# Moving part of the q/k feature-map work from GpSimd to VectorE, with the exponential ring's reuse wait adapted

A Trainium2 kernel in raw Bass, reviewed for correctness before it was run.

## The reference

~~~python
import numpy as np
import jax
import jax.numpy as jnp
def _softmax(x, axis=-1):
    return jax.nn.softmax(x, axis=axis)
def _gelu(x):
    return jax.nn.gelu(x, approximate=True)
def _silu(x):
    return jax.nn.silu(x)
def _sigmoid(x):
    return jax.nn.sigmoid(x)
def _layernorm(x, axis=-1, eps=1e-05):
    m = jnp.mean(x, axis=axis, keepdims=True)
    v = jnp.var(x, axis=axis, keepdims=True)
    return (x - m) / jnp.sqrt(v + eps)
def _scatter_add(tgt, idx, src, axis=0):
    return tgt.at[idx].add(src)
def _segment_sum(src, seg, n):
    return jax.ops.segment_sum(src, seg, n)
kernel_name = 'mk_prb_d2_jaxref_r8_d3ea71'
def setup_inputs(seed: int=0):
    np.random.seed(seed)
    _w = jnp.asarray
    def _L0_attn_setup():
        import jax, jax.numpy as jnp
        import numpy as np
        NUM_HEADS = 16
        LN_EPS = 1e-05
        FEAT_EPS = 0.0001
        key = jax.random.key(seed)
        ks = jax.random.split(key, 4)
        B, L, D = (2, 256, 128)
        scale = 0.02
        return {'x': jax.random.normal(ks[0], (B, L, D), dtype=jnp.float32), 'Wqkv': jax.random.normal(ks[1], (3 * D, D), dtype=jnp.float32) * scale, 'bqkv': jnp.zeros((3 * D,), dtype=jnp.float32), 'Wout': jax.random.normal(ks[2], (D, D), dtype=jnp.float32) * scale, 'bout': jnp.zeros((D,), dtype=jnp.float32), 'gamma': jnp.ones((D,), dtype=jnp.float32), 'beta': jnp.zeros((D,), dtype=jnp.float32)}
    _L0_attn_in = _L0_attn_setup()
    def _L0_ffn_setup():
        import jax, jax.numpy as jnp
        import numpy as np
        H = 128
        F = 512
        E = 8
        TOP_K = 2
        B, S = (1, 256)
        key = jax.random.key(seed)
        k0, k1, k2, k3 = jax.random.split(key, 4)
        hidden_states = jax.random.normal(k0, (B, S, H), dtype=jnp.float32)
        gate_w = jax.random.normal(k1, (E, H), dtype=jnp.float32) * 0.02
        gate_up_w = jax.random.normal(k2, (E, 2 * F, H), dtype=jnp.float32) * 0.02
        down_w = jax.random.normal(k3, (E, H, F), dtype=jnp.float32) * 0.02
        return {'hidden_states': hidden_states, 'gate_w': gate_w, 'gate_up_w': gate_up_w, 'down_w': down_w}
    _L0_ffn_in = _L0_ffn_setup()
    def _L1_attn_setup():
        import jax, jax.numpy as jnp
        import numpy as np
        from jax import lax
        L, B, S, D, H = (2, 8, 256, 128, 128)
        LOG_H0 = float(np.log(0.5))
        def _log_g(x):
            return jnp.where(x >= 0, jnp.log(jnp.where(x >= 0, x + 0.5, 1.0)), -jax.nn.softplus(-x))
        def _mingru_layer(x, Wz, bz, Wh, bh):
            k = jnp.einsum('bsd,hd->bsh', x, Wz) + bz
            log_z = -jax.nn.softplus(-k)
            log_coeffs = -jax.nn.softplus(k)
            pre_h = jnp.einsum('bsd,hd->bsh', x, Wh) + bh
            log_values = log_z + _log_g(pre_h)
            Bq = x.shape[0]
            log_coeffs = jnp.pad(log_coeffs, ((0, 0), (1, 0), (0, 0)))
            log_values = jnp.concatenate([jnp.full((Bq, 1, log_values.shape[-1]), LOG_H0, dtype=log_values.dtype), log_values], axis=1)
            a_star = jnp.cumsum(log_coeffs, axis=1)
            log_h = a_star + lax.cumlogsumexp(log_values - a_star, axis=1)
            return jnp.exp(log_h)[:, 1:]
        key = jax.random.key(seed)
        ks = jax.random.split(key, 5)
        stdv = 1.0 / np.sqrt(D)
        u = lambda k, shp: jax.random.uniform(k, shp, jnp.float32, -stdv, stdv)
        return {'x': jax.random.normal(ks[0], (B, S, D), jnp.float32), 'Wz': u(ks[1], (L, H, D)), 'bz': u(ks[2], (L, H)), 'Wh': u(ks[3], (L, H, D)), 'bh': u(ks[4], (L, H))}
    _L1_attn_in = _L1_attn_setup()
    def _L1_ffn_setup():
        import jax, jax.numpy as jnp
        import numpy as np
        EPS = 1e-12
        def _l2norm(v):
            n = jnp.sqrt(jnp.sum(v * v, axis=-1, keepdims=True))
            return v / jnp.maximum(n, EPS)
        key = jax.random.key(seed)
        ks = jax.random.split(key, 6)
        B, S, D, F, E = (2, 256, 128, 512, 8)
        std = 0.02
        return {'x': jax.random.normal(ks[0], (B, S, D), jnp.float32), 'Wp': jax.random.normal(ks[1], (D, D), jnp.float32) * (1.0 / np.sqrt(D)), 'sim_matrix': jax.random.normal(ks[2], (E, D), jnp.float32) * std, 'temperature': jnp.asarray(1.0, jnp.float32), 'W1': jax.random.normal(ks[3], (E, D, F), jnp.float32) * (1.0 / np.sqrt(D)), 'b1': jnp.zeros((E, F), jnp.float32), 'W2': jax.random.normal(ks[4], (E, F, D), jnp.float32) * (1.0 / np.sqrt(F)), 'b2': jnp.zeros((E, D), jnp.float32)}
    _L1_ffn_in = _L1_ffn_setup()
    _d = {'L0_attn_x': _L0_attn_in['x'], 'L0_attn_Wqkv': _L0_attn_in['Wqkv'], 'L0_attn_bqkv': _L0_attn_in['bqkv'], 'L0_attn_Wout': _L0_attn_in['Wout'], 'L0_attn_bout': _L0_attn_in['bout'], 'L0_attn_gamma': _L0_attn_in['gamma'], 'L0_attn_beta': _L0_attn_in['beta'], 'L0_ffn_gate_w': _L0_ffn_in['gate_w'], 'L0_ffn_gate_up_w': _L0_ffn_in['gate_up_w'], 'L0_ffn_down_w': _L0_ffn_in['down_w'], 'L1_attn_Wz': _L1_attn_in['Wz'], 'L1_attn_bz': _L1_attn_in['bz'], 'L1_attn_Wh': _L1_attn_in['Wh'], 'L1_attn_bh': _L1_attn_in['bh'], 'L1_ffn_Wp': _L1_ffn_in['Wp'], 'L1_ffn_sim_matrix': _L1_ffn_in['sim_matrix'], 'L1_ffn_temperature': _L1_ffn_in['temperature'], 'L1_ffn_W1': _L1_ffn_in['W1'], 'L1_ffn_b1': _L1_ffn_in['b1'], 'L1_ffn_W2': _L1_ffn_in['W2'], 'L1_ffn_b2': _L1_ffn_in['b2']}
    _x0 = _d['L0_attn_x']
    _d['L0_attn_x'] = jax.random.normal(jax.random.fold_in(jax.random.key(seed), 1), (8, 512, 128), dtype=_x0.dtype)
    del _x0
    return _d
def reference(L0_attn_x, L0_attn_Wqkv, L0_attn_bqkv, L0_attn_Wout, L0_attn_bout, L0_attn_gamma, L0_attn_beta, L0_ffn_gate_w, L0_ffn_gate_up_w, L0_ffn_down_w, L1_attn_Wz, L1_attn_bz, L1_attn_Wh, L1_attn_bh, L1_ffn_Wp, L1_ffn_sim_matrix, L1_ffn_temperature, L1_ffn_W1, L1_ffn_b1, L1_ffn_W2, L1_ffn_b2):
    def _L0_attn_ref(x, Wqkv, bqkv, Wout, bout, gamma, beta):
        import jax, jax.numpy as jnp
        import numpy as np
        NUM_HEADS = 16
        LN_EPS = 1e-05
        FEAT_EPS = 0.0001
        B, L, D = x.shape
        H = NUM_HEADS
        E = D // H
        qkv = x @ Wqkv.T + bqkv
        q, k, v = jnp.split(qkv, 3, axis=-1)
        q = q.reshape(B, L, H, E)
        k = k.reshape(B, L, H, E)
        v = v.reshape(B, L, H, E)
        q = (jax.nn.elu(q) + 1.0 + FEAT_EPS) / jnp.sqrt(jnp.asarray(E, q.dtype))
        k = jax.nn.elu(k) + 1.0 + FEAT_EPS
        kv = jnp.einsum('blhe,blhf->blhef', k, v)
        kv_cumsum = jnp.cumsum(kv, axis=1)
        k_cumsum = jnp.cumsum(k, axis=1)
        num = jnp.einsum('blhe,blhef->blhf', q, kv_cumsum)
        den = jnp.einsum('blhe,blhe->blh', q, k_cumsum)[..., None] + FEAT_EPS
        out = (num / den).reshape(B, L, D)
        out = out @ Wout.T + bout
        mu = jnp.mean(out, axis=-1, keepdims=True)
        var = jnp.var(out, axis=-1, keepdims=True)
        return (out - mu) / jnp.sqrt(var + LN_EPS) * gamma + beta
    def _L0_ffn_ref(hidden_states, gate_w, gate_up_w, down_w):
        import jax, jax.numpy as jnp
        import numpy as np
        H = 128
        F = 512
        E = 8
        TOP_K = 2
        B, S = (1, 256)
        b, s, h = hidden_states.shape
        x = hidden_states.reshape(-1, h)
        router_logits = x @ gate_w.T
        probs = jax.nn.softmax(router_logits.astype(jnp.float32), axis=-1)
        topw, sel = jax.lax.top_k(probs, TOP_K)
        topw = topw / jnp.sum(topw, axis=-1, keepdims=True)
        topw = topw.astype(x.dtype)
        combine = jnp.sum(jax.nn.one_hot(sel, E, dtype=x.dtype) * topw[..., None], axis=1)
        gu = jnp.einsum('th,efh->etf', x, gate_up_w)
        gate, up = (gu[..., :F], gu[..., F:])
        hact = up * jax.nn.gelu(gate, approximate=False)
        expert_out = jnp.einsum('etf,ehf->eth', hact, down_w)
        out = jnp.einsum('eth,te->th', expert_out, combine)
        return out.reshape(b, s, h)
    def _L1_attn_ref(x, Wz, bz, Wh, bh):
        import jax, jax.numpy as jnp
        import numpy as np
        from jax import lax
        L, B, S, D, H = (2, 8, 256, 128, 128)
        LOG_H0 = float(np.log(0.5))
        def _log_g(x):
            return jnp.where(x >= 0, jnp.log(jnp.where(x >= 0, x + 0.5, 1.0)), -jax.nn.softplus(-x))
        def _mingru_layer(x, Wz, bz, Wh, bh):
            k = jnp.einsum('bsd,hd->bsh', x, Wz) + bz
            log_z = -jax.nn.softplus(-k)
            log_coeffs = -jax.nn.softplus(k)
            pre_h = jnp.einsum('bsd,hd->bsh', x, Wh) + bh
            log_values = log_z + _log_g(pre_h)
            Bq = x.shape[0]
            log_coeffs = jnp.pad(log_coeffs, ((0, 0), (1, 0), (0, 0)))
            log_values = jnp.concatenate([jnp.full((Bq, 1, log_values.shape[-1]), LOG_H0, dtype=log_values.dtype), log_values], axis=1)
            a_star = jnp.cumsum(log_coeffs, axis=1)
            log_h = a_star + lax.cumlogsumexp(log_values - a_star, axis=1)
            return jnp.exp(log_h)[:, 1:]
        h = x
        for l in range(Wz.shape[0]):
            h = _mingru_layer(h, Wz[l], bz[l], Wh[l], bh[l])
        return h
    def _L1_ffn_ref(x, Wp, sim_matrix, temperature, W1, b1, W2, b2):
        import jax, jax.numpy as jnp
        import numpy as np
        EPS = 1e-12
        def _l2norm(v):
            n = jnp.sqrt(jnp.sum(v * v, axis=-1, keepdims=True))
            return v / jnp.maximum(n, EPS)
        E = sim_matrix.shape[0]
        top_k = 2
        proj = jnp.einsum('bsd,ed->bse', x, Wp)
        pn = _l2norm(proj)
        sn = _l2norm(sim_matrix)
        gate_scores = jnp.einsum('bsd,ed->bse', pn, sn) / temperature
        top_v, top_i = jax.lax.top_k(gate_scores, top_k)
        gate_probs = jax.nn.softmax(top_v, axis=-1)
        comb = jnp.sum(jax.nn.one_hot(top_i, E, dtype=x.dtype) * gate_probs[..., None], axis=-2)
        h = jax.nn.gelu(jnp.einsum('bsd,edf->ebsf', x, W1) + b1[:, None, None, :], approximate=False)
        eo = jnp.einsum('ebsf,efd->ebsd', h, W2) + b2[:, None, None, :]
        out = jnp.einsum('ebsd,bse->bsd', eo, comb)
        return out
    x = L0_attn_x
    xn = _layernorm(x, axis=-1)
    x = x + _L0_attn_ref(xn, L0_attn_Wqkv, L0_attn_bqkv, L0_attn_Wout, L0_attn_bout, L0_attn_gamma, L0_attn_beta) + _L0_ffn_ref(xn, L0_ffn_gate_w, L0_ffn_gate_up_w, L0_ffn_down_w)
    xn = _layernorm(x, axis=-1)
    x = x + _L1_attn_ref(xn, L1_attn_Wz, L1_attn_bz, L1_attn_Wh, L1_attn_bh) + _L1_ffn_ref(xn, L1_ffn_Wp, L1_ffn_sim_matrix, L1_ffn_temperature, L1_ffn_W1, L1_ffn_b1, L1_ffn_W2, L1_ffn_b2)
    return x
_drawn_inputs = setup_inputs
def setup_inputs(seed=0):
    import zlib
    import numpy as np
    out = dict(_drawn_inputs(seed))
    spreads = {'L0_attn_bqkv': (0.0, 0.1),
     'L0_attn_bout': (0.0, 0.1),
     'L0_attn_gamma': (1.0, 0.2),
     'L0_attn_beta': (0.0, 0.1),
     'L1_ffn_b1': (0.0, 0.284),
     'L1_ffn_b2': (0.0, 0.1)}
    factors = {'L0_ffn_gate_w': 3.692,
     'L0_ffn_gate_up_w': 3.408,
     'L0_ffn_down_w': 3.741,
     'L1_attn_Wz': 6.576,
     'L1_attn_bz': 64.0,
     'L1_attn_bh': 2.746}
    for name, (base, spread) in spreads.items():
        noise = np.random.default_rng([zlib.crc32(name.encode()), seed]).standard_normal(out[name].shape)
        drawn = base * np.exp(spread * noise) if base else spread * noise
        out[name] = jnp.asarray(drawn.astype(out[name].dtype))
    for name, factor in factors.items():
        out[name] = (out[name] * factor).astype(out[name].dtype)
    return out
~~~

## The kernel before

This version passed the check below.

Parts that the change does not touch are left out, as marked.

~~~python
import concourse.bass as bass
from concourse import mybir
from concourse.alu_op_type import AluOpType as ALU
from contextlib import ExitStack
P = 128
B, S, D = 8, 512, 128
NT = B * S // P
TPS = S // P
H, HE = 16, 8
E, F = 8, 512
FC = F // P
NBLK = 2 * NT + E
ROW = D + 2
TAG, WGT = D, D + 1
FEAT_EPS = 1e-4
LN_EPS = 1e-5
NORM_EPS = 1e-12
LOADS = 4
TPL = NT // LOADS
NXG, NXT, NYB = 8, 3, 4
NEXP = 8
BIG = 3.0e38
EARLY, SHARE = 3, 4
FEAT_POOL = 12
O_FROM = 8
ROUTE_STEPS = 60
class Chain:
    def __init__(self, engine, sem):
        self.engine, self.sem, self.n = engine, sem, 0
    def add(self, ins):
        ins.then_inc(self.sem, 1)
        self.n += 1
    def wait(self):
        self.engine.wait_ge(self.sem, self.n)
    def link(self, ins):
        self.add(ins)
        self.wait()
def after(engine, sem, n):
    if n > 0:
        engine.wait_ge(sem, n)
def build(nc, x_d, wqkv_d, bqkv_d, wout_d, bout_d, gamma_d, beta_d, gatew_d, gu_d, dw_d,
          wz_d, bz_d, wh_d, bh_d, wp_d, sim_d, temp_d, w1_d, b1_d, w2_d, b2_d, list0_d, list1_d, res_d, out_d):
    fp32, bf16 = mybir.dt.float32, mybir.dt.bfloat16
    i32, u32 = mybir.dt.int32, mybir.dt.uint32
    ACT = mybir.ActivationFunctionType
    AX = mybir.AxisListType
    ctx = ExitStack()
    with ctx:
        def sb(name, shape, dt=fp32):
            return ctx.enter_context(nc.sbuf_tensor(name, shape, dt))
        def sem(name):
            return ctx.enter_context(nc.semaphore(name))
        def sems(name, n=2):
            return [sem(f"{name}{k}") for k in range(n)]
        x = sb("x", [P, NT * D])
        xn = sb("xn", [P, NT * ROW])
        xnT = sb("xnT", [P, NT * P])
        attn_o = xnT
        gu = sb("gu", [P, E * 2 * F])
        dw = sb("dw", [P, E * FC * D])
        y = [gu[:, k * NT * D:(k + 1) * NT * D] for k in range(2)]
        big = sb("big", [P, 3 * NT * D])
        w1 = big[:, 0:E * F]
        w2 = big[:, E * F:2 * E * F]
        b1b = big[:, 2 * E * F:3 * E * F]
        b2b = sb("b2b", [P, E * D])
        scr = sb("scr", [P, 6144])
        qTb = sb("qTb", [P, 2 * S])
        tmp = sb("tmp", [P, 2048])
        ident = sb("ident", [P, P])
        ones = sb("ones", [P, NT * E])
        tri = sb("tri", [P, P])
        smask = sb("smask", [P, P + H])
        upper16 = sb("upper16", [P, P], bf16)
        ones16 = sb("ones16", [P, P], bf16)
        rev = sb("rev", [P, E])
        blk_start = sb("blk_start", [1, NBLK])
        wqkv = sb("wqkv", [P, 3 * D])
        wout = sb("wout", [P, D])
        gatew = sb("gatew", [P, E])
        wz = sb("wz", [P, 2 * D])
        wh = sb("wh", [P, 2 * D])
        wps = sb("wps", [P, D + E])
        wpT = sb("wpT", [P, D])
        bzh = sb("bzh", [P, 4])
        bzh2 = sb("bzh2", [P, 4])
        bqkvb = sb("bqkvb", [P, 3 * D])
        boutr = sb("boutr", [1, D])
        gammab = sb("gammab", [P, D])
        betab = sb("betab", [P, D])
        tempb = sb("tempb", [P, 1])
        rtemp = sb("rtemp", [P, 1])
        sim = sb("sim", [E, D])
        simn = sb("simn", [E, 4])
        simT = sb("simT", [P, E])
        state = sb("state", [P, (TPS - 1) * (P + H)])
        st = sb("st", [P, NT * 6])
        sto = sb("sto", [P, NBLK * E])
        ln = sb("ln", [P, 8 * NT])
        lg = sb("lg", [P, NT * E])
        rs = [sb(f"rs{k}", [P, NT]) for k in range(8)]
        r9 = sb("r9", [P, E + 1])
        r8 = [sb(f"r8_{k}", [P, E]) for k in range(5)]
        r8i = [sb(f"r8i_{k}", [P, E], i32) for k in range(2)]
        m16 = sb("m16", [P, NT * E], bf16)
        wgt = [sb(f"wgt{k}", [P, NT]) for k in range(2)]
        dst = [[sb(f"dst{l}_{k}", [P, NT], u32) for k in range(2)] for l in range(2)]
        bexf = sb("bexf", [1, NBLK])
        bex = [sb(f"bex{l}", [1, NBLK], i32) for l in range(2)]
        def part(a, at, size, n):
            return [a[:, at + k * size:at + (k + 1) * size] for k in range(n)]
        rt = part(tmp, 0, NT * E, 8)
        NEX = 4
        QKV_BANKS = (2, 6)
        ex = part(scr, 0, S, NEX)
        kvx = part(scr, 0, 1024, 2) + [tmp[:, 1024:2048]]
        pr = part(scr, 2048, 1024, 2)
        red = part(scr, 4096, S, 2)
        att = scr[:, 5120:5632]
        aT = scr[:, 5632:6144]
        kq = tmp[:, 0:S]
        dred, rden = part(lg, 0, TPS * H, 2)
        qT = part(qTb, 0, S, 2)
        stt = part(state, 0, P + H, TPS - 1)
        fa = part(scr, 0, F, 2)
        fh = part(scr, 1024, F, 2)
        hT = part(scr, 2048, F, 2)
        xg = part(scr, 3072, ROW, NXG)
        xgT = part(scr, 3072 + NXG * ROW, P, NXT)
        yb = part(scr, 3072 + NXG * ROW + NXT * P, D, NYB)
        sq = part(scr, 0, S, 2)
        ga, gz, gs, gh1, gh2 = (part(scr, 1024 * k, S, 2) for k in range(5))
        def col(a, k):
            return a.rearrange("p (t r) -> p t r", r=ROW)[:, :, k]
        NG = gu.shape[1] // ROW
        FILL = [(gu[:, 0:NG * ROW], 0, NG), (dw[:, 0:(NBLK - NG) * ROW], NG, NBLK - NG)]
        ps = ctx.enter_context(nc.psum_tensor("ps", [P, 8 * 512], fp32))
        bank = part(ps, 0, 512, 8)
        x_in = sems("x_in", LOADS)
        small_in, gu_in, dw_in, w2_in = sem("small_in"), sem("gu_in"), sem("dw_in"), sem("w2_in")
        list_filled = sems("list_filled")
        pool_step, dve_step = sem("pool_step"), sem("dve_step")
        consts_ready, fill_ready = sem("consts_ready"), sem("fill_ready")
        var_ready, sqrt_ready = sem("var_ready"), sem("sqrt_ready")
        rstd_ready = sem("rstd_ready")
        xn_dve, xn_act = sem("xn_dve"), sem("xn_act")
        xT_psum, xT_ready, scored = sem("xT_psum"), sem("xT_ready"), sem("scored")
        proj_psum, proj_ready, proj_read = sem("proj_psum"), sem("proj_ready"), sem("proj_read")
        gap_ready, gap_exp, picks_ready = sem("gap_ready"), sem("gap_exp"), sem("picks_ready")
        weights_ready = sem("weights_ready")
        ranks_psum, dest_ready, blocks_ready = sem("ranks_psum"), sem("dest_ready"), sem("blocks_ready")
        feat_max, feat_dve = sem("feat_max"), sem("feat_dve")
        norms_ready, sim_sq, sim_root = sem("norms_ready"), sem("sim_sq"), sem("sim_root")
        listed = sems("listed", 4)
        simn_ready, simT_psum, simT_ready = sem("simn_ready"), sem("simT_psum"), sem("simT_ready")
        qkv_psum, qkv_biased, feat_exp, feat_ready = sem("qkv_psum"), sem("qkv_biased"), sem("feat_exp"), sem("feat_ready")
        kvx_ready, kvx_pool = sem("kvx_ready"), sem("kvx_pool")
        tri_psum, ksum_psum, prod_ready = sem("tri_psum"), sem("ksum_psum"), sem("prod_ready")
        kq_ready, state_psum, state_ready = sem("kq_ready"), sem("state_psum"), sem("state_ready")
        inter_psum, sums_ready, att_ready = sem("inter_psum"), sem("sums_ready"), sem("att_ready")
        qT_psum, qT_ready, aT_psum, aT_ready = sem("qT_psum"), sem("qT_ready"), sem("aT_psum"), sem("aT_ready")
        o_psum, o_ready = sem("o_psum"), sem("o_ready")
        o_normed, attn_added = sem("o_normed"), sem("attn_added")
        xg_in = sems("xg_in", NXG)
        xgT_psum, xgT_ready = sem("xgT_psum"), sem("xgT_ready")
        gate_psum, up_psum, act_ready, pre_ready = sem("gate_psum"), sem("up_psum"), sem("act_ready"), sem("pre_ready")
        h_ready, hT_psum, hT_ready = sem("h_ready"), sem("hT_psum"), sem("hT_ready")
        y_psum, y_ready = sem("y_psum"), sem("y_ready")
        y_out = sems("y_out", NYB)
        y_in = [sems(f"y_in{l}_", LOADS) for l in range(2)]
        y_summed, x_added = sem("y_summed"), sem("x_added")
        gru_psum, gru_act, gru_scan = sem("gru_psum"), sem("gru_act"), sem("gru_scan")
        gruT_psum, gruT_added = sem("gruT_psum"), sem("gruT_added")
        out_ready, stored = sem("out_ready"), sem("stored")
        block = ctx.enter_context(nc.Block())
        SMALL = [(wqkv, wqkv_d), (wout, wout_d), (gatew, gatew_d), (wz, wz_d), (wh, wh_d), (wps[:, 0:D], wp_d),
                 (boutr, bout_d), (bzh[:, 0:2], bz_d), (bzh[:, 2:4], bh_d), (sim, sim_d)]
        BCAST = [(bqkvb, bqkv_d), (gammab, gamma_d), (betab, beta_d), (tempb, temp_d), (b2b, b2_d)]
        NSMALL = 16 * (len(SMALL) + len(BCAST))
# ... lines 180 to 193 left out
        def outer(engine, t):
            after(engine, tri_psum, t - 2)
            return engine.tensor_tensor(out=kvx[t % 3].rearrange("p (h f e) -> p h f e", h=H, f=HE),
                                        in0=heads(qkv(t, 2)).unsqueeze(3).to_broadcast([P, H, HE, HE]),
# ... lines 198 to 204 left out
        def _(sp):
# ... lines 206 to 231 left out
            def load_results(l):
# ... lines 233 to 235 left out
                if l == 0:
                    sp.wait_ge(y_psum, n)
                else:
                    sp.wait_ge(x_added, LOADS)
                for k in range(LOADS):
# ... lines 241 to 254 left out
        def _(pool):
# ... lines 256 to 299 left out
            def put_result(n):
                pool.wait_ge(y_ready, n + 1)
                pool.indirect_dma_start(res_d, bass.IndirectOffsetOnAxis(ap=xg[n % NXG][:, TAG:TAG + 1].bitcast(u32), axis=0),
                                        yb[n % NYB], None).then_inc(y_out[n % NYB], 16)
            for u in range(FEAT_POOL):
                qk = big[:, 2 * u * 3 * D:(2 * u + 2) * 3 * D].rearrange("p (t c) -> p t c", t=2)[:, :, 0:2 * D]
                pool.wait_ge(feat_max, u + 1)
                c.link(pool.tensor_scalar(ex[u % NEX], ex[u % NEX], 1.0, None, ALU.min))
                pool.tensor_tensor(out=qk, in0=ex[u % NEX].rearrange("p (t c) -> p t c", t=2), in1=qk, op=ALU.add)\
                    .then_inc(feat_ready, 1)
            pool.wait_ge(feat_ready, FEAT_POOL)
            pool.wait_ge(feat_dve, NT // 2 - FEAT_POOL)
            pool.wait_ge(blocks_ready, 1)
            for t in range(NT):
# ... lines 314 to 342 left out
        def _(pe):
# ... lines 344 to 348 left out
            def to_channels(l):
                for g in range(B + 1):
                    if g < B:
                        n = l * B + g
                        pe.wait_ge(xn_dve, (n + 1) * TPS // 2)
                        pe.wait_ge(xn_act, (n + 1) * TPS // 2)
                        after(pe, xT_ready, n - 1)
                        for j in range(TPS):
                            t = g * TPS + j
# ... lines 358 to 361 left out
            def to_qkv(u):
                after(pe, qkv_biased, u - 1)
                for k in range(2):
                    t = 2 * u + k
# ... lines 366 to 388 left out
            def running(t):
                pair = 2 * (t % 2)
                if by_pool(t):
                    pe.wait_ge(kvx_pool, outers(t))
                else:
                    pe.wait_ge(kvx_ready, outers(t))
                after(pe, prod_ready, t - 1)
                mm(bank[pair], tri[:], kvx[t % 3][:, 0:512], start=True, stop=True)
                mm(bank[pair + 1], tri[:], kvx[t % 3][:, 512:1024], start=True, stop=True).then_inc(tri_psum, 1)
            def ksums(t):
                if t % TPS == 0:
                    after(pe, kq_ready, t // TPS)
                mm(bank[6][:, cols(t % TPS)], tri[:], qkv(t, 1), start=True, stop=True).then_inc(ksum_psum, 1)
            def update(t):
                g, j = t // TPS, t % TPS
                after(pe, state_ready, g * (TPS - 1) + j)
                mm(bank[5][:, 0:P], qkv(t, 1), qkv(t, 2), start=(j == 0), stop=True, skip_group_check=True)
                mm(bank[5][:, P:P + H], qkv(t, 1), ones[:, 0:H], start=False, stop=True,
                   skip_group_check=True).then_inc(state_psum, 1)
            def across(g):
                pe.wait_ge(state_ready, (g + 1) * (TPS - 1))
                pe.wait_ge(qT_ready, g + 1)
                after(pe, sums_ready, g)
                for j in range(1, TPS):
                    lhs = qT[g % 2][:, cols(j)]
                    mm(bank[7][:, cols(j)], lhs, stt[j - 1][:, 0:P], start=True, stop=True)
                    ins = mm(bank[7][:, cols(j, H)], lhs, stt[j - 1][:, P:P + H], start=True, stop=True)
                ins.then_inc(inter_psum, 1)
            def xpose_out(g):
                pe.wait_ge(att_ready, g + 1)
                pe.wait_ge(qT_ready, g + 1)
                for j in range(TPS):
                    ins = xpose(bank[4][:, cols(j)], att[:, cols(j)], ident[:])
                ins.then_inc(aT_psum, 1)
            def project(g):
                pe.wait_ge(aT_ready, g + 1)
                for j in range(TPS):
                    mm(bank[4][:, cols(j)], ones[0:1, 0:P], boutr[:], start=True, stop=False)
                    ins = mm(bank[4][:, cols(j)], aT[:, cols(j)], wout[:], start=False, stop=True)
                ins.then_inc(o_psum, 1)
            def xpose_q(g):
                if g:
                    pe.wait_ge(o_ready, g)
                else:
                    pe.wait_ge(picks_ready, 1)
                for j in range(TPS):
                    ins = xpose(bank[4][:, cols(j)], qkv(g * TPS + j, 0), ident[:])
                ins.then_inc(qT_psum, 1)
            for g in range(B):
                t = g * TPS
                running(t)
                if g:
                    across(g - 1)
                else:
                    pe.wait_ge(dest_ready, 1)
                update(t)
                ksums(t)
                running(t + 1)
                update(t + 1)
                ksums(t + 1)
                if g:
                    xpose_out(g - 1)
                running(t + 2)
                update(t + 2)
                ksums(t + 2)
                if g:
                    project(g - 1)
                running(t + 3)
                xpose_q(g)
                ksums(t + 3)
            across(B - 1)
            def ffn(l):
                wa, wb, wid = (gu, dw[:], 2 * F) if l == 0 else (w1, w2, F)
                first = l * NBLK
                def load_xpose(n):
                    pe.wait_ge(xg_in[n % NXG], 16 * (n // NXG + 1))
                    after(pe, xgT_ready, n)
                    xpose(bank[6][:, cols(n % NXT)], xg[n % NXG][:, 0:D], ident[:]).then_inc(xgT_psum, 1)
                def expert(n):
                    return pe.value_load(bex[l][0:1, n - first:n - first + 1], min_val=0, max_val=E - 1)
                def up(n, e):
                    pe.wait_ge(xgT_ready, n + 1)
                    after(pe, pre_ready if l else act_ready, n - first - 1)
                    mm(bank[n % 2], xgT[n % NXT], wa[:, bass.ds(e * wid, F)], start=True, stop=True).then_inc(gate_psum, 1)
                    if l == 0:
                        after(pe, h_ready, n - 1)
                        mm(bank[2 + n % 2], xgT[n % NXT], wa[:, bass.ds(e * wid + F, F)], start=True, stop=True)\
                            .then_inc(up_psum, 1)
                def down(n, e):
                    pe.wait_ge(hT_ready, n + 1)
                    after(pe, y_ready, n)
                    for fc in range(FC):
                        ins = mm(bank[7][:, cols(n % 2)], hT[n % 2][:, cols(fc)],
                                 wb[:, bass.ds(e * FC * D + fc * D, D)], start=(fc == 0), stop=(fc == FC - 1))
                    ins.then_inc(y_psum, 1)
                def xpose_h(n):
                    pe.wait_ge(h_ready, n + 1)
                    after(pe, hT_ready, n)
                    for fc in range(FC):
                        ins = xpose(bank[5][:, cols(fc)], fh[n % 2][:, cols(fc)], ident[:])
                    ins.then_inc(hT_psum, 1)
                pe.wait_ge(blocks_ready, l + 1)
                load_xpose(first)
                load_xpose(first + 1)
                e = {0: expert(first)}
                for b in range(NBLK + 2):
                    n = first + b
                    if b < NBLK:
                        up(n, e[b])
                    if b + 2 < NBLK:
                        load_xpose(n + 2)
                    if l == 0 and b == 0:
                        xpose_out(B - 1)
                        pe.wait_ge(state_ready, B * (TPS - 1))
                    if l == 0 and b == 2:
                        pe.wait_ge(sums_ready, B)
                    if b >= 2:
                        down(n - 2, e.pop(b - 2))
                    if 1 <= b <= NBLK:
                        xpose_h(n - 1)
                    if l == 0 and b == 1:
                        project(B - 1)
                    if b + 1 < NBLK:
                        e[b + 1] = expert(n + 1)
            pe.wait_ge(gu_in, 16)
            pe.wait_ge(dw_in, 16)
            pe.wait_ge(kq_ready, B)
            ffn(0)
            for g in to_channels(1):
                pe.wait_ge(xT_ready, B + g + 1)
                after(pe, proj_ready, g - 1)
                for j in range(TPS):
                    at = (2 + 2 * (g % 2)) * 512 + j * 256
                    ins = mm(ps[:, at:at + D + E], xnT[:, cols(g * TPS + j)], wps[:], start=True, stop=True)
                ins.then_inc(proj_psum, 1)
            def gru(l, g):
                n = 2 * g + l if g else l
                s = l
                after(pe, gru_scan, order.index((l, g - 1)) + 1 if g else 0)
                if l:
                    pe.wait_ge(gru_scan, order.index((0, g)) + 1)
                rhs = xnT[:, cols(g, S)] if l == 0 else gh1[g % 2]
                mm(bank[2 * s], wz[:, cols(l)], rhs, start=True, stop=True)
                mm(bank[2 * s + 1], wh[:, cols(l)], rhs, start=True, stop=True).then_inc(gru_psum, 1)
            def gru_out(g):
                pe.wait_ge(gru_scan, order.index((1, g)) + 1)
                after(pe, gruT_added, g)
                for j in range(TPS):
                    ins = xpose(bank[7][:, cols(j)], gh2[g % 2][:, cols(j)], ident[:])
                ins.then_inc(gruT_psum, 1)
            gru(0, 0)
            ranks(1)
            gru(0, 1)
            for g in range(B):
                gru(1, g)
                if g + 2 < B:
                    gru(0, g + 2)
                gru_out(g)
            pe.wait_ge(w2_in, 16 * 3 * E)
            pe.wait_ge(gruT_added, B)
            pe.wait_ge(dest_ready, 2)
            ffn(1)
        @block.scalar
        def _(act):
            fn = nc.scalar.activation
            for to, src in SMALL:
                act.dma_start(to[:], src).then_inc(small_in, 16)
            for to, src in BCAST:
                act.dma_start(to[:], src.partition_broadcast(P)).then_inc(small_in, 16)
            def normalise(l, t):
                fn(xn[:, t * ROW:t * ROW + D], x[:, t * D:(t + 1) * D], ACT.Identity, bias=ln[:, 2 * NT + t:2 * NT + t + 1],
                   scale=ln[:, NT + t:NT + t + 1]).then_inc(xn_act, 1)
            def exponentials(u):
                act.wait_ge(qkv_biased, u + 1)
                after(act, feat_ready, u - NEX + 1)
                qk = big[:, 2 * u * 3 * D:(2 * u + 2) * 3 * D].rearrange("p (t c) -> p t c", t=2)[:, :, 0:2 * D]
                fn(ex[u % NEX].rearrange("p (t c) -> p t c", t=2), qk, ACT.Exp).then_inc(feat_exp, 1)
            LAG = 4
            def tokens(l):
                def root(k):
                    act.wait_ge(var_ready, (LOADS + 1) * l + k + 1)
                    c8 = slice(3 * NT + k * TPL, 3 * NT + (k + 1) * TPL)
                    d8 = slice(4 * NT + k * TPL, 4 * NT + (k + 1) * TPL)
                    fn(ln[:, d8], ln[:, c8], ACT.Sqrt).then_inc(sqrt_ready, 1)
                def normalise_group(k):
                    act.wait_ge(rstd_ready, (LOADS + 1) * l + k + 1)
                    for t in range(k * TPL + 1, (k + 1) * TPL, 2):
                        normalise(l, t)
                def evict_xT(g):
                    act.wait_ge(xT_psum, l * B + g + 1)
                    fn(xnT[:, g * S:(g + 1) * S], bank[g % 2], ACT.Copy).then_inc(xT_ready, 1)
                def evict_projection(g):
                    act.wait_ge(proj_psum, g + 1)
                    after(act, proj_read, g - 1)
                    at = (2 + 2 * (g % 2)) * 512
                    pj = ps[:, at:at + 1024].rearrange("p (j c) -> p j c", j=TPS)
                    fn(sq[g % 2].rearrange("p (j c) -> p j c", j=TPS), pj[:, :, 0:D], ACT.Square)
                    fn(lg[:, g * TPS * E:(g + 1) * TPS * E].rearrange("p (j e) -> p j e", j=TPS),
                       pj[:, :, D:D + E], ACT.Copy).then_inc(proj_ready, 1)
                def evict_sequence(g):
                    evict_xT(g)
                    if l == 0 and g >= LAG:
                        exponentials(g - LAG)
                    if l == 1 and g:
                        evict_projection(g - 1)
                root(0)
                root(1)
                if l:
                    for p in range(2):
                        act.wait_ge(listed[p], 16 * NT)
                for k in range(LOADS):
                    normalise_group(k)
                    if l == 0 and k == LOADS - 1:
                        act.wait_ge(sim_sq, 1)
                        fn(simn[:, 1:2], simn[:, 0:1], ACT.Sqrt).then_inc(sim_root, 1)
                    if k:
                        evict_sequence(2 * k - 2)
                    if k + 2 < LOADS:
                        root(k + 2)
                    if k:
                        evict_sequence(2 * k - 1)
                for g in (B - 2, B - 1):
                    evict_sequence(g)
                if l:
                    evict_projection(B - 1)
            def gap_exps(l):
                act.wait_ge(gap_ready, l + 1)
                fn(rs[5][:], rs[4][:], ACT.Exp).then_inc(gap_exp, 1)
            act.wait_ge(var_ready, 1)
            tokens(0)
            for u in range(B - LAG, NT // 2):
                exponentials(u)
                if u == B + 1:
                    gap_exps(0)
            def evict_aT(g):
                act.wait_ge(aT_psum, g + 1)
                fn(aT, bank[4], ACT.Copy).then_inc(aT_ready, 1)
            def evict_o(g):
                act.wait_ge(o_psum, g + 1)
                fn(attn_o[:, g * S:(g + 1) * S], bank[4], ACT.Copy).then_inc(o_ready, 1)
            for g in range(B):
                if g:
                    evict_aT(g - 1)
                    evict_o(g - 1)
                act.wait_ge(qT_psum, g + 1)
                fn(qT[g % 2], bank[4], ACT.Copy).then_inc(qT_ready, 1)
            def ffn(l):
                first = l * NBLK
                def evict_x(n):
                    act.wait_ge(xgT_psum, n + 1)
                    after(act, gate_psum if l else up_psum, n - NXT + 1)
                    fn(xgT[n % NXT], bank[6][:, (n % NXT) * P:(n % NXT + 1) * P], ACT.Copy).then_inc(xgT_ready, 1)
                def evict_h(n):
                    act.wait_ge(hT_psum, n + 1)
                    after(act, y_psum, n - 1)
                    fn(hT[n % 2], bank[5], ACT.Copy).then_inc(hT_ready, 1)
                evict_x(first)
                evict_x(first + 1)
                for b in range(NBLK):
                    n = first + b
                    if l == 0:
                        act.wait_ge(gate_psum, n + 1)
                        after(act, h_ready, n - 1)
                        fn(fa[n % 2], bank[n % 2], ACT.Gelu).then_inc(act_ready, 1)
                        if b == 4:
                            act.wait_ge(var_ready, LOADS + 1)
                            fn(ln[:, 4 * NT:5 * NT], ln[:, 3 * NT:4 * NT], ACT.Sqrt).then_inc(sqrt_ready, 1)
                        if O_FROM <= b < O_FROM + NT:
                            t0 = b - O_FROM
                            if t0 == 0:
                                act.wait_ge(rstd_ready, LOADS + 1)
                            fn(attn_o[:, t0 * D:(t0 + 1) * D], attn_o[:, t0 * D:(t0 + 1) * D], ACT.Identity,
                               bias=ln[:, 2 * NT + t0:2 * NT + t0 + 1], scale=ln[:, NT + t0:NT + t0 + 1]).then_inc(o_normed, 1)
                    else:
                        act.wait_ge(pre_ready, b + 1)
                        after(act, hT_psum, n - 1)
                        fn(fh[n % 2], fa[n % 2], ACT.Gelu).then_inc(h_ready, 1)
                    if b + 2 < NBLK:
                        evict_x(n + 2)
                    if l == 0 and b < 2:
                        (evict_aT, evict_o)[b](B - 1)
                    if l and b:
                        evict_h(n - 1)
                if l:
                    evict_h(first + NBLK - 1)
            ffn(0)
            tokens(1)
            act.wait_ge(norms_ready, 1)
            fn(rs[2][:], rs[0][:], ACT.Sqrt).then_inc(sqrt_ready, 1)
            gap_exps(1)
            for n, (l, g) in enumerate(order):
                act.wait_ge(gru_psum, n + 1)
                s = g % 2
                last = max([k for k in range(n) if order[k][1] % 2 == s], default=-1)
                after(act, gru_scan, last + 1)
                fn(ga[s], bank[2 * l], ACT.Sigmoid, bias=bzh2[:, l:l + 1], scale=-1.0)
                fn(gz[s], bank[2 * l], ACT.Sigmoid, bias=bzh[:, l:l + 1])
                fn(gs[s], bank[2 * l + 1], ACT.Sigmoid, bias=bzh[:, 2 + l:3 + l]).then_inc(gru_act, 1)
            ffn(1)
        @block.vector
        def _(dve):
            v = nc.vector
            c = Chain(dve, dve_step)
            def three(a, n=E):
                return a.rearrange("p (t e) -> p t e", e=n)
            def variances(stats, k0, k1):
                st6 = stats[:, k0 * 6:k1 * 6].rearrange("p (t k) -> p t k", k=6)
                mean, var, a, b2, m2 = (ln[:, k * NT + k0:k * NT + k1] for k in (0, 3, 5, 6, 7))
                c.add(v.tensor_tensor(out=a, in0=st6[:, :, 1], in1=st6[:, :, 4], op=ALU.add))
                c.add(v.tensor_tensor(out=b2, in0=st6[:, :, 1], in1=st6[:, :, 4], op=ALU.subtract))
                c.link(v.tensor_tensor(out=m2, in0=st6[:, :, 2], in1=st6[:, :, 5], op=ALU.add))
                c.add(v.tensor_scalar(mean, a, 0.5, None, ALU.mult))
                c.link(v.tensor_tensor(out=b2, in0=b2, in1=b2, op=ALU.mult))
                c.link(v.scalar_tensor_tensor(out=m2, in0=b2, scalar=D / 4.0, in1=m2, op0=ALU.mult, op1=ALU.add))
                v.tensor_scalar(var, m2, 1.0 / D, LN_EPS, ALU.mult, ALU.add).then_inc(var_ready, 1)
            def inverse_root(r, root, value, t):
                c.link(v.reciprocal(r, root))
                c.link(v.tensor_tensor(out=t, in0=r, in1=r, op=ALU.mult))
                c.link(v.tensor_tensor(out=t, in0=t, in1=value, op=ALU.mult))
                c.link(v.tensor_scalar(t, t, -0.5, 1.5, ALU.mult, ALU.add))
                c.link(v.tensor_tensor(out=r, in0=r, in1=t, op=ALU.mult))
            def rstds(k0, k1):
                mean, rstd, shift, var, root, t = (ln[:, k * NT + k0:k * NT + k1] for k in (0, 1, 2, 3, 4, 5))
                inverse_root(rstd, root, var, t)
                v.scalar_tensor_tensor(out=shift, in0=mean, scalar=-1.0, in1=rstd, op0=ALU.mult, op1=ALU.mult)\
                    .then_inc(rstd_ready, 1)
            def moments(k):
                for t in range(k * TPL, (k + 1) * TPL):
                    c.add(v.bn_stats(st[:, t * 6:(t + 1) * 6], x[:, t * D:(t + 1) * D]))
                c.wait()
# ... lines 719 to 726 left out
            def route(l):
# ... lines 728 to 764 left out
                for k, oh in enumerate((oh1, oh2)):
# ... lines 766 to 769 left out
                    if k:
                        ins.then_inc(dest_ready, 1)
                    else:
                        yield ins
                cmpb = sto[0:1, :]
# ... lines 775 to 806 left out
            for u in range(NT // 2):
# ... lines 808 to 822 left out
                if u >= B:
                    advance(steps, 3)
                if u >= FEAT_POOL:
                    dve.wait_ge(feat_max, u + 1)
                    v.scalar_tensor_tensor(out=qk, in0=ex[u % NEX].rearrange("p (t c) -> p t c", t=2), scalar=1.0, in1=qk,
                                           op0=ALU.min, op1=ALU.add).then_inc(feat_dve, 1)
                if u >= B:
                    advance(steps, 2)
# ... lines 831 to 835 left out
            v.tensor_copy(wps[:, D:D + E], bank[0][:, 0:E]).then_inc(simT_ready, 1)
            dve.wait_ge(feat_ready, FEAT_POOL)
            dve.wait_ge(feat_dve, NT // 2 - FEAT_POOL)
            def query(t):
                pair = 2 * (t % 2)
# ... lines 841 to 860 left out
            def divide(g):
# ... lines 862 to 869 left out
                c.link(v.reciprocal(rden, rden))
                after(dve, aT_psum, g)
                v.tensor_tensor(out=heads(att), in0=heads(r), in1=rden.unsqueeze(2).to_broadcast([P, TPS * H, HE]),
                                op=ALU.mult).then_inc(att_ready, 1)
# ... lines 874 to 879 left out
            for t in range(NT):
# ... lines 881 to 887 left out
                if j < TPS - 1:
                    mask(t)
                else:
                    k_sums(g)
                if j == TPS - 1 and g:
                    stats(g - 1)
            divide(B - 1)
            def ffn(l):
# ... lines 896 to 899 left out
                def hidden(n):
                    if l == 0:
                        dve.wait_ge(up_psum, n + 1)
                        dve.wait_ge(act_ready, n + 1)
                        after(dve, hT_psum, n - 1)
                        v.tensor_tensor(out=fh[n % 2], in0=bank[2 + n % 2], in1=fa[n % 2], op=ALU.mult)\
                            .then_inc(h_ready, 1)
                    else:
                        dve.wait_ge(gate_psum, n + 1)
                        after(dve, h_ready, n - 1)
                        v.tensor_tensor(out=fa[n % 2], in0=bank[n % 2], in1=b1b[:, bass.ds(e[n] * F, F)], op=ALU.add)\
                            .then_inc(pre_ready, 1)
                def evict_h(n):
                    dve.wait_ge(hT_psum, n + 1)
                    after(dve, y_psum, n - 1)
                    v.tensor_copy(hT[n % 2], bank[5]).then_inc(hT_ready, 1)
                def evict_y(n):
# ... lines 917 to 980 left out
            for n, (l, g) in enumerate(order):
# ... lines 982 to 987 left out
                if l == 1:
                    after(dve, gruT_psum, g - 1)
                else:
                    after(dve, gru_psum, order.index((1, g - 2)) + 1 if g >= 2 else 0)
                v.tensor_tensor_scan(out=h, data0=ga[s], data1=gz[s], initial=0.5, op0=ALU.mult, op1=ALU.add)\
                    .then_inc(gru_scan, 1)
# ... lines 994 to 1000 left out
def kernel(**inputs):
# ... lines 1002 to 1025 left out
    for name, v in laid.items():
        v = _np.ascontiguousarray(v)
        arrays[f"in_{name}"] = v
        args.append(nc.dram_tensor(f"in_{name}", v.shape, _mybir.dt.from_np(v.dtype), kind="ExternalInput").ap())
    f32 = _mybir.dt.float32
    for l in range(2):
        args.append(nc.dram_tensor(f"sorted_tokens{l}", (NBLK * P, ROW), f32, kind="Internal").ap())
    args.append(nc.dram_tensor("results", ((2 * NT + NBLK) * P, D), f32, kind="Internal").ap())
    args.append(nc.dram_tensor("out", (B, S, D), f32, kind="ExternalOutput").ap())
# ... lines 1035 to 1037 left out
~~~

## The change

Layer 0's attention needs elu(q)+1 and elu(k)+1 for 16 pairs of token tiles. ScalarE computes the exponential into a four-slot ring, VectorE takes max(q,0), and either GpSimd or VectorE combines the two as min(exp,1)+max. The change gives GpSimd the first 8 pairs instead of 12 and VectorE the last 8, to shorten the GpSimd span. Because slots are now released by both engines, ScalarE's wait before reusing a slot names the semaphore of whichever engine consumed the previous occupant.

~~~diff
--- before.py
+++ after.py
@@ -20,9 +20,9 @@
 NXG, NXT, NYB = 8, 3, 4
 NEXP = 8
 BIG = 3.0e38
 EARLY, SHARE = 3, 4
-FEAT_POOL = 12
+FEAT_POOL = 8
 O_FROM = 8
 ROUTE_STEPS = 60
 class Chain:
     def __init__(self, engine, sem):
@@ -559,9 +559,12 @@
                 fn(xn[:, t * ROW:t * ROW + D], x[:, t * D:(t + 1) * D], ACT.Identity, bias=ln[:, 2 * NT + t:2 * NT + t + 1],
                    scale=ln[:, NT + t:NT + t + 1]).then_inc(xn_act, 1)
             def exponentials(u):
                 act.wait_ge(qkv_biased, u + 1)
-                after(act, feat_ready, u - NEX + 1)
+                if u - NEX < FEAT_POOL:
+                    after(act, feat_ready, u - NEX + 1)
+                else:
+                    act.wait_ge(feat_dve, u - NEX - FEAT_POOL + 1)
                 qk = big[:, 2 * u * 3 * D:(2 * u + 2) * 3 * D].rearrange("p (t c) -> p t c", t=2)[:, :, 0:2 * D]
                 fn(ex[u % NEX].rearrange("p (t c) -> p t c", t=2), qk, ACT.Exp).then_inc(feat_exp, 1)
             LAG = 4
             def tokens(l):
~~~

## The check

The check is the build for the chip, then a run in the instruction-level simulator with its race detector on. The run must end, and the outputs must be finite and agree with the reference within bounds. The ways it can end:

A. it passes
B. a data race: two accesses to the same memory (SBUF, PSUM or DRAM) that nothing orders, a PSUM bank conflict among them
C. a semaphore race: a wait that different increments can meet, or an increment or clear that is not ordered with a wait and can change what the wait sees
D. deadlock or hang: instructions wait on each other for ever, whether the build finds the cycle, the simulator stops, or the run times out
E. NaN or inf turns up in an output or on the way
F. wrong values: finite, but they differ from the reference by more than the check allows
G. a read of memory that was never written or still holds another tile's data, or an access out of bounds
H. the build refuses the kernel: no space, an operand or instruction that the hardware rules do not allow, or a check of the builder such as low-precision accumulation
I. the chip stops the program with an error

## The review, before the run

The constants are `NT` = 32, so 16 pairs, with `NEX` = 4 ring slots. `FEAT_POOL` = 8 gives GpSimd pairs 0–7 and VectorE pairs 8–15.

**Ring reuse in `ex` (highest risk).** `exponentials(u)` overwrites the slot that pair u-4 used.
- For u = 0–3 the count is zero or negative, and `after` emits nothing.
- For u = 4–11, u-4 is 0–7, a GpSimd pair. The wait is `feat_ready` ≥ u-3, which is 1 to 8. GpSimd increments exactly 8 times, on the add that last reads the slot.
- For u = 12–15, u-4 is 8–11, a VectorE pair. The wait is `feat_dve` ≥ u-11, which is 1 to 4. The first increment comes from pair 8, the second from pair 9, and so on.
- With the old wait left in place, u = 12 would have asked `feat_ready` for 9, which never arrives. The new branch removes that hang, and the boundary `u - NEX < FEAT_POOL` is exact.

**VectorE consumer.** The guard `if u >= FEAT_POOL` now fires at u = 8–15. It waits `feat_max` ≥ u+1 before `scalar_tensor_tensor`, so the same-engine read of `qk` after the max is fenced. The max overwrites what the exponential reads, so it must already follow `feat_exp`; that wait is in lines left out, but pairs 12–15 relied on the same path before. The combines on GpSimd and VectorE touch different `qk` regions, because `big` has one region per pair and is not recycled here.

**Totals before `scr` is reused.** `kvx[0]` and `kvx[1]` lie over all four `ex` slots. Both engines that write `kvx` first wait `feat_ready` ≥ `FEAT_POOL` (8 of 8) and `feat_dve` ≥ `NT // 2 - FEAT_POOL` (8 of 8). Both counts scale with the constant. PE reads k features only after `kvx_ready` or `kvx_pool`, so it inherits that order. `xpose_q` follows `running` and is covered as well.

**`tmp` overlap.** `kvx[2]` shares `tmp` with the routing scratch `rt`. GpSimd still waits `blocks_ready` before its tile loop, and finishing its feature loop sooner does not bypass that wait.

**Deadlock.** The new edge is ScalarE's exp(12..15) on VectorE's pairs 8..11.
- Pair 8 on VectorE needs exp(8), which needs GpSimd pair 4, which needs `feat_max` 5. All of these are earlier.
- VectorE's combine sits after `advance(steps, 3)`, so a routing step could stand in front of it. The routing result that ScalarE supplies is `gap_exp`, issued after exp(9). Reaching it needs `feat_ready` ≥ 6 and `gap_ready`, and never a VectorE combine.
- The number of routing steps per trip is unchanged, so the earlier `gap_ready`/`gap_exp` interleaving holds. The added instruction waits only on VectorE's own max.

**Semaphore attribution.** In the code shown, `feat_ready` is incremented only by GpSimd and `feat_dve` only by VectorE, each in program order. ScalarE's waits on intermediate `feat_dve` counts have the same form as its waits on `qkv_biased`. There is no clear.

**Chain counters.** GpSimd's `c.link` counts in Python, so four fewer trips lower increments and waits together.

**Shapes and numerics.** The combine has the same operands, dtype and [P, 2, 256] views as pairs 12–15 had before. GpSimd's min-then-add and VectorE's fused form compute the same fp32 expression. No allocation changes, and all inputs are SBUF tensors starting at partition 0.

**Least trust:** the VectorE loop around the combine, where the max and the routing steps are partly out of view. A hidden lag there is excluded, since the wait on `feat_max` ≥ u+1 at trip u already had to be met at u = 12–15.

Chances: A 94%, B 2%, C 1%, D 2%, E 0.2%, F 0.4%, G 0.2%, H 0.1%, I 0.1%.

Forecast: A.

## The result

The version passed the check.

## An earlier try

An earlier version of this change deadlocked:

~~~text
DeadlockException: Deadlock detected!
simulate(): machine quiescent with 22 timeline(s) still parked — deadlock:
  core 0 I-11698: parked on SemWait { wait: SyncWait { sync_type: semaphore, id: 147, ant_name: Some("feat_ready"), wait_mode: sem_ge_imm, wait_value: Some(9), wait_reg: None }, receive_overhead_ns: 8 }
  core 0 I-11700: parked on DeviceAcquire { device: Engine { engine: Activation, component: WAIT_STAGE }, role: OTHER, parts: DeviceParts { mask: 65535, mode: 0 } }
  core 0 I-13314: parked on SemWait { wait: SyncWait { sync_type: semaphore, id: 146, ant_name: Some("feat_exp"), wait_mode: sem_ge_imm, wait_value: Some(13), wait_reg: None }, receive_overhead_ns: 7 }
  core 0 I-13316: parked on DeviceAcquire { device: Engine { engine: DVE, component: WAIT_STAGE }, role: OTHER, parts: DeviceParts { mask: 65535, mode: 0 } }
  core 0 I-13318: parked on DeviceAcquire { device: Engine { engine: DVE, component: WAIT_STAGE }, role: OTHER, parts: DeviceParts { mask: 65535, mode: 0 } }
  core 0 I-13320: parked on DeviceAcquire { device: Engine { engine: DVE, component: WAIT_STAGE }, role: OTHER, parts: DeviceParts { mask: 65535, mode: 0 } }
[cut]
~~~

From that version to this one:

~~~diff
--- before.py
+++ after.py
@@ -554,19 +554,22 @@
             for to, src in SMALL:
                 act.dma_start(to[:], src).then_inc(small_in, 16)
             for to, src in BCAST:
                 act.dma_start(to[:], src.partition_broadcast(P)).then_inc(small_in, 16)
             def normalise(l, t):
                 fn(xn[:, t * ROW:t * ROW + D], x[:, t * D:(t + 1) * D], ACT.Identity, bias=ln[:, 2 * NT + t:2 * NT + t + 1],
                    scale=ln[:, NT + t:NT + t + 1]).then_inc(xn_act, 1)
             def exponentials(u):
                 act.wait_ge(qkv_biased, u + 1)
-                after(act, feat_ready, u - NEX + 1)
+                if u - NEX < FEAT_POOL:
+                    after(act, feat_ready, u - NEX + 1)
+                else:
+                    act.wait_ge(feat_dve, u - NEX - FEAT_POOL + 1)
                 qk = big[:, 2 * u * 3 * D:(2 * u + 2) * 3 * D].rearrange("p (t c) -> p t c", t=2)[:, :, 0:2 * D]
                 fn(ex[u % NEX].rearrange("p (t c) -> p t c", t=2), qk, ACT.Exp).then_inc(feat_exp, 1)
             LAG = 4
             def tokens(l):
                 def root(k):
                     act.wait_ge(var_ready, (LOADS + 1) * l + k + 1)
                     c8 = slice(3 * NT + k * TPL, 3 * NT + (k + 1) * TPL)
                     d8 = slice(4 * NT + k * TPL, 4 * NT + (k + 1) * TPL)
                     fn(ln[:, d8], ln[:, c8], ACT.Sqrt).then_inc(sqrt_ready, 1)
~~~

## Which parts matter

Each of these was run through the same check:

- the change without its part at lines 24 to 24 (from `FEAT_POOL = 12`) of the kernel before: passed the check
- the change without its part at lines 563 to 563 (from `after(act, feat_ready, u - NEX + 1)`) of the kernel before: deadlocked ("DeadlockException: Deadlock detected! / simulate(): machine quiescent with 22 timeline(s) still parked — deadlock: /   core 0 I-11698: parked on SemWait { wait: SyncWait { sync_type: semaphore, id: 147, ant_name: Some("feat_ready"), wait_mode: sem_ge_imm, wait_value: Some(9), wait_reg: None }, receive_overhead_ns: 8 }")

## Why

There are `NT // 2` = 16 pairs and `NEX` = 4 slots in `ex`. `exponentials(u)` overwrites the slot of pair u-4, so its waits must cover the last read of that slot.

**Why the old wait was enough before.** With `FEAT_POOL` = 12, the last slot to be reused belongs to pair 15-4 = 11, which is a GpSimd pair. VectorE's pairs 12–15 had no successor in the ring, so `feat_ready` covered every reuse. Once the constant drops below `NT // 2 - NEX`, some reused slots are released by VectorE.

**What the change does about it.** `if u - NEX < FEAT_POOL` sends u = 4–11 to `feat_ready` with counts 1–8. GpSimd supplies exactly 8, one per trip of `for u in range(FEAT_POOL)`. For u = 12–15, `act.wait_ge(feat_dve, u - NEX - FEAT_POOL + 1)` asks for 1–4. VectorE raises `feat_dve` once for each of pairs 8–15, on the instruction that reads the slot, so count 1 means pair 8 has been read.

**What the runs decide.** With `FEAT_POOL = 8` and the old wait, the kernel deadlocked, both as the earlier try and as the run without the part at line 563.
- In code order, ScalarE's parked wait is the second one in `exponentials(12)`, since u - 4 + 1 = 9 there. GpSimd's increments lie in a loop that ends after u = 7.
- ScalarE therefore waits for `feat_ready` = 9 from a loop that stops at 8. The message shows this: `"feat_ready"` with `wait_value: Some(9)`.
- The root is a count that is never reached, not a circle of waits. The other semaphore wait printed is on `"feat_exp"` for 13. The exponentials are issued in order, so the thirteenth is pair 12, the one that never started.

The new wait with `FEAT_POOL = 12` passed. There u - 4 is at most 11, the second branch is never taken, and the program equals the old one. That run says nothing about the new branch; only the full version does.

**Reuse of `scr`.** `kvx[0]` and `kvx[1]` cover columns 0–2047, exactly the four `ex` slots. GpSimd and VectorE each wait for `feat_ready` ≥ `FEAT_POOL` and `feat_dve` ≥ `NT // 2 - FEAT_POOL`, now 8 and 8. These expressions follow the constant by themselves; the old ring wait did not.

**The new edge.** ScalarE now waits for VectorE's combine in the middle of the loop. VectorE's combine stands behind `dve.wait_ge(feat_max, u + 1)`, and pair 8 needs the exponential of pair 8, which waits for `qkv_biased` ≥ 9 and `feat_ready` ≥ 5. No wait shown on this path points to a later trip. The routing steps between are partly left out, so the passing run is what closes that place.

**Slips to avoid.** With `<=` in the branch, u = 12 would again ask `feat_ready` for 9 and hang as above (not run). Without the `+ 1` in the second branch, u = 12 would ask for 0 and each later pair for one release too few, so this wait would no longer keep ScalarE off a slot that VectorE still reads; whether `qkv_biased`, raised in lines left out, would still order the two is not shown (not run).

**Not settled.** No timing is shown, so the runs do not tell whether moving four pairs helps. No run of a `FEAT_POOL` other than 8 and 12 is shown.

## On a chip

The pass does not say how the moved work runs beside GpSimd: the Trainium skill's SBUF page says that a VectorE instruction with two SBUF inputs, as the combine has, contends with a GpSimd instruction that reads SBUF, and the later one blocks. By the semaphores in the code this should affect time and not values; no chip run is shown.

## The review in hindsight

The forecast was right. The deciding step was the ring reuse counted by trip: u = 4–11 against 8 GpSimd increments, then u = 12–15 against `feat_dve` 1–4. The sentence "With the old wait left in place, u = 12 would have asked `feat_ready` for 9, which never arrives" was confirmed to the number by the deadlocked run.

The review also checked the two full-count waits ahead of the `kvx` writes and found that they scale with the constant, which the code supports.

One phrase is too strong: reaching `gap_exp` needs "never a VectorE combine". If `gap_ready` comes from VectorE's routing steps, that engine's program order may put the combine of pair 8 in front of it. The conclusion survives because, as the review says two sentences later, the combine waits only on `feat_max`.

## What to carry to other kernels

When work is moved from one engine to another, list every wait that stands for "the consumer has released this slot" and check which engine consumes that slot on each trip. In a ring of N slots no reuse within the ring waits for the last N items (a later use of the same memory still must), so a wait on one engine's semaphore can be enough for one split and hang for another. Compare the largest count a wait asks for with the trips of the loop that increments it. A run with the old constant does not exercise a branch that only the new constant reaches.
